# A change to a kernel

A Trainium2 kernel in raw Bass. Each change is traced through the code before it is run; then its result is given, and at the end why.

## The inputs

From the reference program:

~~~python
kernel_name = 'mk_decoder_postln_d1_seqx_r8_180b69'
~~~

The reference program's inputs, by name, type and shape:

~~~text
x: float32 [4, 256, 256]
ctx_2048: float32 [4, 256, 256]
L0_attn_W_K: float32 [16, 128, 256]
L0_attn_W_Q: float32 [16, 128, 256]
L0_attn_W_V: float32 [16, 128, 256]
L0_attn_W_O: float32 [256, 2048]
L0_xattn_q_w: float32 [256, 256]
L0_xattn_q_b: float32 [256]
L0_xattn_k_w: float32 [256, 256]
L0_xattn_k_b: float32 [256]
L0_xattn_v_w: float32 [256, 256]
L0_xattn_v_b: float32 [256]
L0_xattn_k_img_w: float32 [256, 256]
L0_xattn_k_img_b: float32 [256]
L0_xattn_v_img_w: float32 [256, 256]
L0_xattn_v_img_b: float32 [256]
L0_xattn_o_w: float32 [256, 256]
L0_xattn_o_b: float32 [256]
L0_xattn_norm_q_w: float32 [256]
L0_xattn_norm_k_w: float32 [256]
L0_xattn_norm_k_img_w: float32 [256]
L0_ffn_gate_w: float32 [256, 8]
L0_ffn_gate_b: float32 [8]
L0_ffn_w1: float32 [8, 256, 1024]
L0_ffn_b1: float32 [8, 1024]
L0_ffn_w2: float32 [8, 1024, 256]
L0_ffn_b2: float32 [8, 256]
~~~

## The kernel

This version passes the check below. Parts that the changes do not touch are left out, as marked.

~~~python
import concourse.bass as bass
from concourse import mybir
from contextlib import ExitStack
def build_decoder_layer(nc, xT_d, x_d, w_attn_d, ctxT_d, w_x_d, qb_d, kb_d, vb_d, ob_d, nq_d, nk_d,
                        gate_w_d, gate_b_d, w1_d, b1_d, w2_d, b2_d, xs_d, ys_d, out_d):
    f32 = mybir.dt.float32
    f32r = mybir.dt.float32r
    bf16 = mybir.dt.bfloat16
    u32 = mybir.dt.uint32
    i32 = mybir.dt.int32
    ALU = mybir.AluOpType
    ACT = mybir.ActivationFunctionType
    AX = mybir.AxisListType
    P = 128
    D = 256
    DC = D // P
    B = x_d.shape[1] // 2
    TT = x_d.shape[1]
    N = TT * P
    S = N // B
# ... lines 21 to 23 left out
    STEPS = H * B
    XH = 16
    XD = D // XH
    ITEMS = XH * B
    E = w1_d.shape[0]
# ... lines 29 to 31 left out
    XSCALE = float(XD) ** -0.5
    MASKED = 1e10 * SCALE
    LN_EPS = 1e-5
    RMS_EPS = 1e-6
# ... lines 36 to 41 stand in the diff
        def sem(name):
            return ctx.enter_context(nc.semaphore(name))
        def sb(stack, name, shape, dt=f32):
            return stack.enter_context(nc.sbuf_tensor(name, shape, dt))
        acc = sb(ctx, "acc", [P, TT, D])
        ident = sb(ctx, "ident", [P, P])
        stats = sb(ctx, "stats", [P, TT, 6])
        mv = sb(ctx, "mv", [P, TT, 2])
        rstd = sb(ctx, "rstd", [P, TT])
# ... lines 51 to 58 stand in the diff
        qrs = sb(ctx, "qrs", [P, TT])
        ctxT = sb(ctx, "ctxT", [P, DC, N])
        w_x = sb(ctx, "w_x", [P, 4, DC, D])
        rows_bc = sb(ctx, "rows_bc", [P, 5, D])
        vb_col = sb(ctx, "vb_col", [P, DC])
        w1 = [sb(ctx, f"w1_{i}", [P, DC, F]) for i in range(2)]
        w2 = [sb(ctx, f"w2_{i}", [P, FC, D]) for i in range(2)]
        b1 = sb(ctx, "b1", [P, E, FC])
# ... lines 67 to 73 stand in the diff
        top_f = sb(ctx, "top_f", [P, TT, 2])
        w12 = sb(ctx, "w12", [P, TT])
        iota_e = sb(ctx, "iota_e", [P, E])
        iota_slot = sb(ctx, "iota_slot", [P, E])
        first = sb(ctx, "first", [P, TT, E])
        second = sb(ctx, "second", [P, TT, E])
        comb = sb(ctx, "comb", [P, TT, E])
        sel = sb(ctx, "sel", [P, TT + 1, E], bf16)
        before = sb(ctx, "before", [P, P], bf16)
# ... lines 83 to 88 stand in the diff
        tiles_i = sb(ctx, "tiles_i", [P, E], i32)
        tiles_f = sb(ctx, "tiles_f", [P, E])
        zeros_e = sb(ctx, "zeros_e", [P, E])
        cum_f = sb(ctx, "cum_f", [P, E])
        cum_i = sb(ctx, "cum_i", [P, E], i32)
        s1 = ExitStack()
        xT_raw = sb(s1, "xT_raw", [P, DC, N])
        xT_hi = sb(s1, "xT_hi", [P, DC, N], f32r)
        xT_lo = sb(s1, "xT_lo", [P, DC, N], f32r)
# ... lines 98 to 104 left out
        QT = [sb(s1, f"QT{i}", [P, N]) for i in range(2)]
        KT = [sb(s1, f"KT{i}", [P, N]) for i in range(2)]
# ... lines 107 to 113 left out
        z_hi = sb(s1, "z_hi", [P, 2, N], f32r)
        z_lo = sb(s1, "z_lo", [P, 2, N], f32r)
# ... lines 116 to 118 left out
        QA = [sb(s2, f"QA{i}", [P, XH // 2, S], f32r) for i in range(2)]
        QB = [sb(s2, f"QB{i}", [P, XH // 2, S], f32r) for i in range(2)]
        Vd = [sb(s2, f"Vd{i}", [P, 2, XH, P]) for i in range(2)]
        q_tok = sb(s2, "q_tok", [P, TT, D])
# ... lines 123 to 125 left out
        xT1 = sb(s2, "xT1", [P, DC, N])
        XK1 = sb(s2, "XK1", [P, XH // 2, S], f32r)
        XK0 = sb(s2, "XK0", [P, XH // 2, S], f32r)
        XK = [XK0, XK1]
        k_tok = sb(s2, "k_tok", [P, TT, D])
        v_tok = sb(s2, "v_tok", [P, TT, D])
        stack = [sb(s2, f"stack{i}", [P, XH, 4 * XD], f32r) for i in range(2)]
        junk = sb(s2, "junk", [P, D])
        qn = sb(s2, "qn", [P, D])
        kn = sb(s2, "kn", [P, D])
# ... lines 136 to 140 left out
        b2 = sb(s3, "b2", [P, E, D])
        xg = sb(s3, "xg", [P, D])
        xgT = sb(s3, "xgT", [P, DC, P])
        hT = sb(s3, "hT", [P, FC, P])
        ys = sb(s3, "ys", [P, D])
        y_lo = sb(s3, "y_lo", [P, TT, D])
        y_hi = sb(s3, "y_hi", [P, TT, D])
# ... lines 148 to 157 left out
        names = """x_in0 x_in1 acc_in wqk_in0 wqk_in1 wv_in wo_in misc_in
            x0_written slots_zeroed
            zeroed ident_ready mask_ready x_split wqk_hi_ready wqk_split wv_hi_ready wv_split wo_hi_ready wo_split
            qk_done qk_evac v_done v_evac s_done s_masked exp_done rinv_ready p_norm pt_done pt_evac
# ... lines 162 to 173 stand in the diff
            body(0, first_pair=True)
            with eng.Fori(1, PAIRS - 1) as p:
                body(p)
            body(PAIRS - 1, last_pair=True)
        ROUNDS = [(0, TT - 2), (TT - 2, TT)]
        STACK_AT = (6, 7, 8, 9, 11, 12, 13, 14)
        def stack_parts(u, normed):
# ... lines 181 to 188 left out
            whole = normed[:, :].rearrange("p (h d) -> p h d", h=XH).unsqueeze(2).to_broadcast([P, XH, 2, XD])
            return hi, lo, whole
        @block.sync
        def _(sp):
            half = N // 2
            sp.dma_start(xT_raw[:, :, 0:half], xT_d[:, :, 0:half]).then_inc(s["x_in0"], 16)
            sp.dma_start(w_raw[:, 0, :], w_attn_d[0, :, 0, :]).then_inc(s["wqk_in0"], 16)
            sp.dma_start(xT_raw[:, :, half:N], xT_d[:, :, half:N]).then_inc(s["x_in1"], 16)
# ... lines 197 to 209 left out
            for n, row in enumerate((qb_d, kb_d, ob_d, nq_d, nk_d)):
# ... lines 211 to 215 left out
            def next_parts(p):
# ... lines 217 to 222 left out
                sp.dma_start(xs_d[bass.ds(p * N, N), :].rearrange("(a b) d -> a (b d)", a=P),
# ... lines 224 to 256 left out
            for t in range(TT):
                sp.wait_ge(s["out_ready"], t + 1)
                sp.dma_start(out_d[:, t, :], acc[:, t, :]).then_inc(s["out_written"], 16)
            sp.wait_ge(s["out_written"], 16 * TT)
        @block.gpsimd
        def _(pool):
            g = nc.gpsimd
            pool.sem_inc(s["xgt_done"], 1)
            pool.sem_inc(s["h_gelu"], FC)
            pool.sem_inc(s["y_evac"], 1)
# ... lines 267 to 279 left out
            g.memset(sel[:, TT, :], 0.0).then_inc(s["ident_ready"], 1)
# ... lines 281 to 283 left out
            g.iota(iota_slot[:, :], pattern=[[CAP, E]], base=0, channel_multiplier=0,
# ... lines 285 to 287 left out
            g.dma_start(ys_d[0:N, :].rearrange("(a b) d -> a (b d)", a=P),
                        w1[0][:, :, :].rearrange("p c f -> p (c f)")).then_inc(s["y_stored"], 16)
            def split(part, hi, lo, hi_sem, hi_count, done):
                pool.nop(nofuse=True)
                g.tensor_copy(hi[:, :], w_raw[:, part, :]).then_inc(hi_sem, 1)
                pool.wait_ge(hi_sem, hi_count)
                g.tensor_tensor(lo[:, :], w_raw[:, part, :], hi[:, :].bitcast(f32), ALU.subtract).then_inc(done, 1)
            def split_wo(p, first_pair=False):
# ... lines 296 to 298 left out
                split(3, wo_hi, wo_lo, s["wo_hi_ready"], p + 1, s["wo_split"])
            def split_parts(p, first_pair=False, last_pair=False):
                if last_pair:
# ... lines 302 to 305 left out
                split(0, wqk_hi[0], wqk_lo[0], s["wqk_hi_ready"], 2 * p + 1, s["wqk_split"])
                pool.wait_ge(s["wv_in"], 16 * p + 32)
                pool.wait_ge(s["v_done"], TT * p + TT)
                split(2, wv_hi, wv_lo, s["wv_hi_ready"], p + 1, s["wv_split"])
# ... lines 310 to 312 left out
                split(1, wqk_hi[1], wqk_lo[1], s["wqk_hi_ready"], 2 * p + 2, s["wqk_split"])
# ... lines 314 to 319 left out
            for i in range(2):
                g.memset(QA[i][:, :, :].bitcast(f32), 0.0).then_inc(s["qzero_ready"], 1)
                g.memset(QB[i][:, :, :].bitcast(f32), 0.0).then_inc(s["qzero_ready"], 1)
            pool_steps = [0]
            def stepped(ins):
                pool_steps[0] += 1
                ins.then_inc(s["pool_step"], 1)
                pool.wait_ge(s["pool_step"], pool_steps[0])
            def stack_make(u):
# ... lines 329 to 338 stand in the diff
                stepped(g.tensor_tensor(kn[:, :], kn[:, :], rows_bc[:, 4 - k, :], ALU.mult))
                if u >= 2:
                    pool.wait_ge(s["stk_done"], 2 * u - 2)
# ... lines 342 to 347 stand in the diff
            for i in range(2):
                g.memset(Vd[i][:, :, :, :], 0.0).then_inc(s["vzero_ready"], 1)
            pool.wait_ge(s["vzero_ready"], 2)
            def v_blocks(b):
# ... lines 352 to 354 left out
                for kc in range(2):
                    for u in range(2):
                        blocks = Vd[b % 2][:, kc, 8 * u:8 * u + 8, :].rearrange("p h n -> p (h n)")
                        diag = bass.AP(blocks.tensor, blocks.offset, [blocks.ap[0], [P + XD, 8], [1, XD]])
# ... lines 359 to 376 stand in the diff
                for t in range(t0, t1):
                    for k in range(2):
# ... lines 379 to 382 left out
            for e in range(E):
                hi = pool.value_load(cum_i[0:1, e:e + 1], min_val=1, max_val=3 * E)
                if e == E - 1:
                    pool.wait_ge(s["y_stored"], lo * 16 + 16)
                    pool.nop(nofuse=True)
                    for t in range(TT):
                        g.indirect_dma_start(y_lo[:, t, :], None, ys_d,
                                             bass.IndirectOffsetOnAxis(ap=slot_i[:, t, 0:1], axis=0))\
                            .then_inc(s["ylo_in"], 16)
                with pool.Fori(lo, hi) as i:
                    pool.wait_ge(s["y_evac"], i + 2)
                    row = nc.s_assert_within((i - lo) * P + e * CAP, e * CAP, (e + 1) * CAP - P,
                                             skip_runtime_bounds_check_because="an expert has at most CAP tokens")
# ... lines 396 to 406 left out
        def _(pe):
# ... lines 408 to 532 left out
            def stack_half(n):
                u, q = n // 2, n % 2
                pe.wait_ge(s["stack_ready"], u + 1)
                if n < 2:
                    pe.wait_ge(s["v_ready"], TT)
                else:
                    pe.wait_ge(s["stk_evac_act"], stack_reads(n - 2)[0])
                    if n > 2:
                        pe.wait_ge(s["stk_evac_dve"], stack_reads(n - 2)[1])
                for hp in range(4 * q, 4 * q + 4):
                    last = nc.tensor.transpose(ps_stack[q][:, (hp % 4) * P:(hp % 4 + 1) * P],
                                               stack[u % 2][:, 2 * hp:2 * hp + 2, :]
                                               .rearrange("p a n -> p (a n)").bitcast(f32), ident[:, :])
                last.then_inc(s["stk_done"], 1)
# ... lines 547 to 565 left out
            def x_scores(j):
                b, h = j // XH, j % XH
                if h == 0:
                    pe.wait_ge(s["stk_evac_act"], stack_reads(8 * b + 7)[0])
                    pe.wait_ge(s["stk_evac_dve"], stack_reads(8 * b + 7)[1])
# ... lines 571 to 586 left out
            def x_pv(j):
                b, h = j // XH, j % XH
                g = j // 8
                if h == 0:
                    pe.wait_ge(s["vd_ready"], 4 * b + 4)
# ... lines 592 to 601 left out
            def xo_unit(t):
                b = t // 2
                pe.wait_ge(s["xz_evac"], 2 * b + 2)
                pe.wait_ge(s["stk_evac_act"], stack_reads(8 * min(b + 1, B - 1) + 7)[0])
                pe.wait_ge(s["stk_evac_dve"], stack_reads(8 * min(b + 1, B - 1) + 7)[1])
                if b == B - 1:
                    pe.wait_ge(s["rank_read"], 1)
                for c in range(DC):
                    last = mm(ps_stack[t % 2][:, 0:D], xz[b % 2][:, c, (t % 2) * P:(t % 2 + 1) * P], w_x[:, 3, c, :],
                              start=c == 0, stop=c == DC - 1)
                last.then_inc(s["xo_done"], 1)
            def x2t_unit(v):
                pe.wait_ge(s["x2_ready"], 2 * v + 2)
                if v >= 2:
                    pe.wait_ge(s["x2t_evac"], v - 1)
# ... lines 617 to 621 left out
            def gate_unit(r):
                t0, t1 = ROUNDS[r]
                pe.wait_ge(s["x2t_evac"], t1 // 2)
# ... lines 625 to 630 left out
            def rank_unit(r):
                t0, t1 = ROUNDS[r]
                end = t1 + 1 if r else t1
                pe.wait_ge(s["sel_ready"], r + 1)
                out = ps_stack[1]
                out = out[:, 0:(TT + 1) * E].rearrange("p (t e) -> p t e", e=E)
                mm(out[:, t0:end, :], before[:, :], sel[:, t0:end, :],
                   start=True, stop=False)
                for t in range(end - 1):
                    a = max(t + 1, t0)
                    last = mm(out[:, a:end, :], ones_bf[:, :], sel[:, t:t + 1, :].to_broadcast([P, end - a, E]),
                              start=False, stop=t == end - 2)
                last.then_inc(s["rank_done"], 1)
            o_unit(PAIRS - 1, 2)
            pv(PAIRS - 1, 7)
            for t in range(3, TT):
                o_unit(PAIRS - 1, t)
                if t >= 4:
                    stack_half(t - 4)
            for t in range(TT):
                xt_unit(t)
                if 1 <= t < 5:
                    q_unit(t - 1)
            for n in range(4, 8):
                stack_half(n)
            for j in range(ITEMS):
# ... lines 657 to 665 left out
                if b + 1 < B and h in STACK_AT:
                    if h == STACK_AT[0] and b >= 1:
# ... lines 668 to 686 stand in the diff
            xo_unit(TT - 1)
            x2t_unit(TT // 2 - 1)
            gate_unit(1)
            rank_unit(1)
# ... lines 691 to 698 left out
            for e in range(E):
# ... lines 700 to 702 left out
                with pe.Fori(lo, hi) as i:
# ... lines 704 to 712 left out
                    for f in range(FC):
                        pe.wait_ge(s["h_gelu"], i * FC + f + FC + 1)
                        last = mm(bank[5][:, 0:D], hT[:, f, :], w2e[:, f, :], start=f == 0, stop=f == FC - 1)
# ... lines 716 to 718 left out
        def _(act):
            A = nc.scalar.activation
            def qk_evac(p, hh, u):
                act.wait_ge(s["qk_done"], 8 * p + 4 * hh + u + 1)
                dst = (QT if u % 2 == 0 else KT)[hh][:, u // 2 * 512:u // 2 * 512 + 512]
                A(dst, ps_qk[u % 2][:, :], ACT.Copy, scale=1.0 if u % 2 == 0 else -SCALE).then_inc(s["qk_evac"], 1)
            def v_evac(p, t):
                act.wait_ge(s["v_done"], TT * p + t + 1)
                A(V[:, t, :], ps_v[:, 0:D], ACT.Copy).then_inc(s["v_evac"], 1)
            def z_high(p, st):
                hh, b = st // B, st % B
                act.wait_ge(s["pv_done"], 8 * p + st + 1)
                A(z_hi[:, hh, b * S:(b + 1) * S], ps_z[:, 0:S], ACT.Copy).then_inc(s["zhi_ready"], 1)
            def exps(p, st, first_pair):
# ... lines 733 to 736 left out
                A(Pr[buf][:, 0:P], Sm[buf][:, 0:P], ACT.Exp, bias=nmax[buf][:, 0:1], scale=-1.0,
# ... lines 738 to 740 left out
            def k_squares(t):
                act.wait_ge(s["k_ready"], t + 1)
                if t >= 1:
                    act.wait_ge(s["k_ss"], t)
                A(junk[:, :], k_tok[:, t, :], ACT.Square, accum_out=kss[:, t:t + 1]).then_inc(s["k_ss"], 1)
            def xv_evac(t):
                act.wait_ge(s["xv_done"], t + 1)
                A(v_tok[:, t, :], ps_qk[t % 2][:, 0:D], ACT.Copy).then_inc(s["v_ready"], 1)
# ... lines 749 to 775 left out
            def stack_read(n):
                b, k, j, q = n // 8, n // 4 % 2, n // 2 % 2, n % 2
                cols = slice(j * P, (j + 1) * P)
                if k == 0 and q == 1:
                    return
                act.wait_ge(s["stk_done"], n + 1)
                if n == 4:
                    act.wait_ge(s["qzero_ready"], 4)
                dst, rows = (XK, slice(0, P)) if k == 0 else (QA, slice(0, P // 2))
                A(dst[b % 2][rows, 4 * q:4 * q + 4, cols], ps_stack[q][rows, :].rearrange("p (a n) -> p a n", a=4),
                  ACT.Copy).then_inc(s["stk_evac_act"], 1)
            def q_squares(t):
                act.wait_ge(s["q_ready"], t + 1)
                if t >= 1:
                    act.wait_ge(s["q_ss"], t)
                else:
                    act.wait_ge(s["k_ss"], TT)
                A(junk[:, :], q_tok[:, t, :], ACT.Square, accum_out=qss[:, t:t + 1]).then_inc(s["q_ss"], 1)
            def xt_evac(t):
                act.wait_ge(s["xt_done"], t + 1)
                A(xT1[:, :, t * P:(t + 1) * P], ps_s[t % 2][:, 0:D].rearrange("p (c n) -> p c n", c=DC),
                  ACT.Copy).then_inc(s["xt_evac"], 1)
            def x_exps(j):
# ... lines 799 to 801 left out
                for qt in range(2):
                    last = A(xP[j % 3][:, qt, :], ps_s[j % 2][:, qt * S:(qt + 1) * S], ACT.Exp,
                             bias=xnmax[j % 3][:, qt:qt + 1], accum_out=xrsum[j % 3][:, qt:qt + 1])
                last.then_inc(s["xexp_done"], 1)
            def xpt_evac(j):
# ... lines 807 to 809 left out
                A(xPT[j % 2][:, :, :], ps_xt[j % 2][:, :].rearrange("p (a n) -> p a n", a=2), ACT.Copy)\
                    .then_inc(s["xpt_evac"], 1)
            def xz_evac(g):
# ... lines 813 to 816 left out
                A(xz[b % 2][:, g % 2, :], bank[4 + g % 2][:, 0:S], ACT.Identity, bias=vb_col[:, g % 2:g % 2 + 1])\
                    .then_inc(s["xz_evac"], 1)
            def x2t_evac(v):
# ... lines 820 to 838 stand in the diff
                b, h = j // XH, j % XH
                if j >= 2:
                    xpt_evac(j - 2)
                x_exps(j)
                if b == 0 and h in (1, 3, 5, 7):
                    if h == 1:
                        q_squares(2)
                        q_squares(3)
                    q_squares(4 + h // 2)
                if b + 1 < B and h - 1 in STACK_AT:
                    stack_read(8 * (b + 1) + STACK_AT.index(h - 1))
# ... lines 850 to 866 stand in the diff
            for e in range(E):
# ... lines 868 to 873 left out
                with act.Fori(lo, hi) as i:
                    for f in range(FC):
                        act.wait_ge(s["h_done"], i * FC + f + 1)
                        A(hT[:, f, :], bank[f % 4][:, 0:P], ACT.Gelu_apprx_tanh, bias=b1[:, e, f:f + 1])\
# ... lines 878 to 885 stand in the diff
            chain_count = [0]
            def chained(ins):
# ... lines 888 to 902 stand in the diff
                for c in range(DC):
                    chained(v.tensor_copy(xT_hi[:, c, cols], xT_raw[:, c, cols]))
                    v.tensor_tensor(xT_lo[:, c, cols], xT_raw[:, c, cols], xT_hi[:, c, cols].bitcast(f32),
                                    ALU.subtract).then_inc(s["x_split"], 1)
            def split_w(part, hi, lo, done):
                chained(v.tensor_copy(hi[:, :], w_raw[:, part, :]))
                v.tensor_tensor(lo[:, :], w_raw[:, part, :], hi[:, :].bitcast(f32), ALU.subtract).then_inc(done, 1)
            def mask_max(p, st, first_pair):
# ... lines 911 to 915 left out
                for a, z in ((0, P), (P, 384)):
                    last = v.tensor_tensor_reduce(out=Sm[buf][:, a:z], in0=ps_s[buf][:, a:z], in1=mask[:, a:z],
                                                  scale=1.0, scalar=BIG, op0=ALU.add, op1=ALU.min,
# ... lines 919 to 925 left out
            def o_add(p, t, start=False):
# ... lines 927 to 930 left out
                v.tensor_tensor(acc[:, t, :], acc[:, t, :], ps_o[:, 0:D], ALU.add).then_inc(s["o_added"], 1)
            def z_low(p, st):
                hh, b = st // B, st % B
                dve.wait_ge(s["zhi_ready"], 8 * p + st + 1)
                cols = slice(b * S, (b + 1) * S)
                v.tensor_tensor(z_lo[:, hh, cols], ps_z[:, 0:S], z_hi[:, hh, cols].bitcast(f32), ALU.subtract)\
                    .then_inc(s["zlo_ready"], 1)
            def normalise(i, buf):
                dve.wait_ge(s["exp_done"], i + 1)
                v.reciprocal(rinv[buf][:, :], rsum[buf][:, :]).then_inc(s["rinv_ready"], 1)
                dve.wait_ge(s["rinv_ready"], i + 1)
                v.tensor_scalar(Pr[buf][:, 0:P], Pr[buf][:, 0:P], rinv[buf][:, 0:1], None, ALU.mult)
                v.tensor_scalar(Pr[buf][:, P:384], Pr[buf][:, P:384], rinv[buf][:, 1:2], None, ALU.mult)\
                    .then_inc(s["p_norm"], 1)
            def k_add(t):
# ... lines 946 to 948 left out
                v.tensor_tensor(k_tok[:, t, :], ps_v[:, 0:D], rows_bc[:, 1, :], ALU.add).then_inc(s["k_ready"], 1)
            def soften(p, first_pair=False, last_pair=False):
                for st in range(8):
# ... lines 952 to 957 left out
                    if st >= 2 or not first_pair:
# ... lines 959 to 968 stand in the diff
                    if st > 0 or not first_pair:
                        pt_evac(8 * p + st - 1, (st - 1) % 2, fill=first_pair and st < 3)
                    normalise(8 * p + st, st % 2)
# ... lines 972 to 977 stand in the diff
            split_x(1)
# ... lines 979 to 985 left out
            def stack_make(u):
                t = u % 2
                dve.wait_ge(s["stack_ready"], u)
                chained(v.scalar_tensor_tensor(out=qn[:, :], in0=q_tok[:, t, :], scalar=qrs[:, t:t + 1],
                                               in1=rows_bc[:, 3, :], op0=ALU.mult, op1=ALU.mult))
                dve.wait_ge(s["stk_done"], 2 * u - 2)
                hi, lo, whole = stack_parts(u, qn)
                chained(v.tensor_copy(hi, whole))
                v.tensor_tensor(lo, whole, hi.bitcast(f32), ALU.subtract).then_inc(s["stack_ready"], 1)
            def stack_read(n):
                b, k, j, q = n // 8, n // 4 % 2, n // 2 % 2, n % 2
                cols = slice(j * P, (j + 1) * P)
                if k == 0 and q == 0:
                    return
                dve.wait_ge(s["stk_done"], n + 1)
                if n == 4:
                    dve.wait_ge(s["qzero_ready"], 4)
                dst, rows = (XK, slice(0, P)) if k == 0 else (QB, slice(P // 2, P))
                v.tensor_copy(dst[b % 2][rows, 4 * q:4 * q + 4, cols],
                              ps_stack[q][rows, :].rearrange("p (a n) -> p a n", a=4)).then_inc(s["stk_evac_dve"], 1)
            def row_stats(t):
                chained(v.bn_stats(stats[:, t, :], acc[:, t, :]))
                return v.bn_aggr(mv[:, t, :], stats[:, t, :])
            def norm_apply(t, ready):
                v.tensor_scalar(acc[:, t, :], acc[:, t, :], mv[:, t, 0:1], rstd[:, t:t + 1],
                                ALU.subtract, ALU.mult).then_inc(ready, 1)
            def q_add(t):
                dve.wait_ge(s["q_done"], t + 1)
                ps = bank[4 + t % 2] if t < 4 else bank[5]
                v.tensor_tensor(q_tok[:, t, :], ps[:, 0:D], rows_bc[:, 0, :], ALU.add).then_inc(s["q_ready"], 1)
            def x_max(j):
                dve.wait_ge(s["xs_done"], j + 1)
                v.tensor_reduce(xnmax[j % 3][:, :], ps_s[j % 2][:, :].rearrange("p (a n) -> p a n", a=2), AX.X,
                                ALU.max, negate=True).then_inc(s["xmax_ready"], 1)
            def x_normalise(j):
                dve.wait_ge(s["xexp_done"], j + 1)
                v.reciprocal(xrinv[j % 3][:, :], xrsum[j % 3][:, :]).then_inc(s["xrinv_ready"], 1)
                dve.wait_ge(s["xrinv_ready"], j + 1)
                for qt in range(2):
# ... lines 1025 to 1036 stand in the diff
                t0, t1 = ROUNDS[r]
                n = t1 - t0
# ... lines 1039 to 1061 stand in the diff
                n = t1 - t0
                chained(v.tensor_copy(top_f[:, t0:t1, :], top_i[:, t0:t1, 0:2]))
                for k, oneh in enumerate((first, second)):
                    last = v.tensor_tensor(oneh[:, t0:t1, :], iota_e[:, :].unsqueeze(1).to_broadcast([P, n, E]),
                                           over_experts(top_f[:, t0:t1, k], t0, t1), ALU.is_equal)
# ... lines 1067 to 1087 stand in the diff
                if r == 0:
                    last.then_inc(s["rank_read"], 1)
# ... lines 1090 to 1100 stand in the diff
                                        ALU.add, ALU.mult))
# ... lines 1102 to 1115 stand in the diff
                    last = v.bn_stats(stats[:, t, :], acc[:, t, :])
# ... lines 1117 to 1124 stand in the diff
            pt_evac(STEPS - 1, 1)
            z_low(PAIRS - 1, 6)
            o_add(PAIRS - 1, 2)
            z_low(PAIRS - 1, 7)
            for t in range(3, TT):
# ... lines 1130 to 1147 stand in the diff
            q_add(3)
            for n in range(4, 8):
                stack_read(n)
            for j in range(ITEMS):
                b, h = j // XH, j % XH
                x_max(j)
                if j >= 1:
# ... lines 1155 to 1164 stand in the diff
                    xo_add(2 * b - 2)
# ... lines 1166 to 1179 stand in the diff
                        gate_select(0)
# ... lines 1181 to 1203 stand in the diff
            for e in range(E):
                hi = dve.value_load(cum_i[0:1, e:e + 1], min_val=1, max_val=3 * E)
                with dve.Fori(lo, hi) as i:
# ... lines 1207 to 1209 left out
                    v.tensor_tensor(ys[:, :], bank[5][:, 0:D], b2[:, e, :], ALU.add).then_inc(s["y_evac"], 1)
                lo = hi
            for t in range(TT):
                dve.wait_ge(s["ylo_in"], 16 * TT)
                last = v.scalar_tensor_tensor(out=acc[:, t, :], in0=y_lo[:, t, :], scalar=w_lh[:, t, 0:1],
                                              in1=acc[:, t, :], op0=ALU.mult, op1=ALU.add)
            chained(last)
            for g in range(TT // 2):
                pair = (2 * g, 2 * g + 1)
                for t in pair:
                    dve.wait_ge(s[f"yhi_in{t}"], 16)
                    last = v.scalar_tensor_tensor(out=acc[:, t, :], in0=y_hi[:, t, :], scalar=w_lh[:, t, 1:2],
                                                  in1=acc[:, t, :], op0=ALU.mult, op1=ALU.add)
                chained(last)
                for t in pair:
                    last = v.bn_stats(stats[:, t, :], acc[:, t, :])
# ... lines 1226 to 1234 stand in the diff
    import numpy as np
    import concourse.bacc as bacc
    from concourse.bass_utils import run_bass_kernel_spmd
    g = {k: np.asarray(a) for k, a in inputs.items()}
    P = 128
# ... lines 1240 to 1283 left out
~~~

## The check

Each version is built for the chip and then run in the instruction-level simulator with its race detector on. The run must end, and the outputs must be finite and agree with the reference within bounds. A version can fail by a data race, a semaphore race, a deadlock, NaN or inf, wrong values, a read of memory that it has not written, or a refusal by the build. The simulator fills memory that was never written with NaN and refuses most reads of bytes that still belong to an earlier tile. The race detector takes semaphore waits and drains, with what follows from them, as order. Queue order serves between TensorE's matmuls and transposes, except in the row-tile case below; on another engine it does not order a compute instruction's write after an earlier compute instruction's read, whatever the distance. It also counts as data races, when nothing orders them, two engines on one PSUM bank and 32-partition quadrant, reads included; two matmuls from different row tiles of one tiling mode into one bank and quadrant; and two Pool instructions in which different Q7 cores both read or both write the same 16 partitions, the cores being counted from each operand's start partition. A wait on an engine's compute instruction covers its earlier compute instructions. Most reads of SBUF or PSUM bytes last written under another tensor's name are refused, padding included.

## Change 1, to the kernel above

~~~diff
--- before.py
+++ after.py
@@ -36,6 +36,7 @@
     PART = 512
     BIG = 3.0e38
     RSQRT_SEED = 1597463007.0
+    AWAY = 4.0 * E * N
     CAP = N
     ctx = ExitStack()
     with ctx:
@@ -51,8 +52,8 @@
         nt_a = sb(ctx, "nt_a", [P, TT])
         nt_b = sb(ctx, "nt_b", [P, TT])
         nt_c = sb(ctx, "nt_c", [P, TT])
-        sd = sb(ctx, "sd", [P, TT])
         eps_ln = sb(ctx, "eps_ln", [P, 1])
+        eps_rms = sb(ctx, "eps_rms", [P, 1])
         kss = sb(ctx, "kss", [P, TT])
         qss = sb(ctx, "qss", [P, TT])
         krs = sb(ctx, "krs", [P, TT])
@@ -67,7 +68,6 @@
         gate_w = sb(ctx, "gate_w", [P, DC, E])
         gate_b = sb(ctx, "gate_b", [P, E])
         logits = sb(ctx, "logits", [P, TT, E])
-        lmax = sb(ctx, "lmax", [P, TT])
         probs = sb(ctx, "probs", [P, TT, E])
         top = sb(ctx, "top", [P, TT, 8])
         top_i = sb(ctx, "top_i", [P, TT, 8], u32)
@@ -83,6 +83,7 @@
         ones_bf = sb(ctx, "ones_bf", [P, P], bf16)
         slot = sb(ctx, "slot", [P, TT, E])
         slot_t = sb(ctx, "slot_t", [P, TT, E])
+        slot_u = sb(ctx, "slot_u", [P, TT, E])
         slot_lh = sb(ctx, "slot_lh", [P, TT, 2])
         slot_i = sb(ctx, "slot_i", [P, TT, 2], i32)
         w_lh = sb(ctx, "w_lh", [P, TT, 2])
@@ -162,12 +163,12 @@
             pv_done zhi_ready zlo_ready o_done o_added chain
             x1_ready xt_done xt_evac
             xk_done xv_done k_ready k_ss v_ready q_done q_ready q_ss
-            pool_step scales_ready stack_ready stk_done stk_evac_act stk_evac_dve qzero_ready vzero_ready vd_ready
+            pool_step krs_ready stats_ready rstd_ready weights_ready stack_ready stk_done stk_evac_act stk_evac_dve qzero_ready vzero_ready vd_ready
             xs_done xmax_ready xexp_done xrinv_ready xp_norm xpt_done xpt_evac xpv_done xz_evac
             xo_done xbias_ready xo_added
             x2_ready x2t_done x2t_evac g_in g_done sub_ready gexp_done sel_ready rank_done rank_read slots_ready cum_ready
             xs_written w_in0 w_in1 b2_in xg_in xgt_done xgt_ready h_done h_gelu y_done y_evac y_stored
-            ylo_in yhi_in0 yhi_in1 yhi_in2 yhi_in3 yhi_in4 yhi_in5 yhi_in6 yhi_in7 fin_stats fin_sd out_ready out_written""".split()
+            ylo_in yhi_in0 yhi_in1 yhi_in2 yhi_in3 yhi_in4 yhi_in5 yhi_in6 yhi_in7 var_ready root_ready out_ready out_written""".split()
         s = {n: sem(n) for n in names}
         block = ctx.enter_context(nc.Block())
         def pairs_loop(eng, body):
@@ -329,10 +330,7 @@
                 b, k, j = u // 4, u // 2 % 2, u % 2
                 t = 2 * b + j
                 src, r = (k_tok, krs) if k == 0 else (q_tok, qrs)
-                if k == 0:
-                    pool.wait_ge(s["scales_ready"], 1)
-                else:
-                    pool.wait_ge(s["scales_ready"], 3 if t < 4 else 4)
+                pool.wait_ge(s["krs_ready"], 1)
                 if u >= 1:
                     pool.wait_ge(s["stack_ready"], u)
                 stepped(g.tensor_scalar(kn[:, :], src[:, t, :], r[:, t:t + 1], None, ALU.mult))
@@ -342,6 +340,20 @@
                 hi, lo, whole = stack_parts(u, kn)
                 stepped(g.tensor_copy(hi, whole))
                 g.tensor_tensor(lo, whole, hi.bitcast(f32), ALU.subtract).then_inc(s["stack_ready"], 1)
+            def rsqrt(dst, src, scale, eps, a, z):
+                x, xh, y, t = nt_a[:, a:z], nt_c[:, a:z], dst[:, a:z], nt_b[:, a:z]
+                stepped(g.tensor_scalar(x, src, scale, eps, ALU.mult, ALU.add))
+                stepped(g.tensor_scalar(xh, x, -0.5, None, ALU.mult))
+                stepped(g.tensor_scalar(y.bitcast(i32), x.bitcast(i32), -0.5, RSQRT_SEED, ALU.mult, ALU.add))
+                for _ in range(3):
+                    stepped(g.tensor_tensor(t, y, y, ALU.mult))
+                    stepped(g.tensor_tensor(t, t, xh, ALU.mult))
+                    stepped(g.tensor_scalar(t, t, 1.5, None, ALU.add))
+                    stepped(g.tensor_tensor(y, y, t, ALU.mult))
+            def q_scale(a, z):
+                pool.wait_ge(s["q_ss"], z)
+                rsqrt(qrs, qss[:, a:z], 1.0 / D, RMS_EPS, a, z)
+                stepped(g.tensor_scalar(qrs[:, a:z], qrs[:, a:z], XSCALE, None, ALU.mult))
             stack_make(0)
             stack_make(1)
             pool.wait_ge(s["o_added"], STEPS)
@@ -359,18 +371,25 @@
                         src = v_tok[:, 2 * b + kc, u * P:(u + 1) * P].rearrange("p (h d) -> p h d", h=8)
                         g.tensor_copy(diag, src).then_inc(s["vd_ready"], 1)
             v_blocks(0)
-            for u in range(4, 8):
-                stack_make(u)
+            stack_make(4)
+            stack_make(5)
+            q_scale(2, 4)
+            stack_make(6)
+            stack_make(7)
             v_blocks(1)
             pool.wait_ge(s["xt_done"], TT)
             for t in range(TT):
                 g.tensor_tensor(acc[:, t, :], acc[:, t, :], rows_bc[:, 2, :], ALU.add).then_inc(s["xbias_ready"], 1)
+            q_scale(4, TT)
             for b in range(2, B):
                 stack_make(4 * b)
                 stack_make(4 * b + 1)
                 v_blocks(b)
                 stack_make(4 * b + 2)
                 stack_make(4 * b + 3)
+            pool.wait_ge(s["stats_ready"], 1)
+            rsqrt(rstd, mv[:, 0:TT - 2, 1], 1.0, LN_EPS, 0, TT - 2)
+            pool.sem_inc(s["rstd_ready"], 1)
             pool.wait_ge(s["slots_zeroed"], 16 * (2 * E - 1))
             for r, (t0, t1) in enumerate(ROUNDS):
                 pool.wait_ge(s["slots_ready"], r + 1)
@@ -668,19 +687,19 @@
                         pe.wait_ge(s["xo_added"], 2 * b)
                     stack_half(8 * (b + 1) + STACK_AT.index(h))
                 if b == B - 1:
-                    if h == 8:
+                    if h == 9:
                         x2t_unit(0)
-                    if h == 9:
+                    if h == 10:
                         x2t_unit(1)
                         x2t_unit(2)
-                    if h == 11:
+                    if h == 12:
                         gate_unit(0)
                 if j >= 3:
                     x_pv(j - 3)
-            rank_unit(0)
             x_transposes(ITEMS - 2)
             x_pv(ITEMS - 3)
             x_transposes(ITEMS - 1)
+            rank_unit(0)
             x_pv(ITEMS - 2)
             x_pv(ITEMS - 1)
             xo_unit(TT - 2)
@@ -820,19 +839,28 @@
                 act.wait_ge(s["x2t_done"], v + 1)
                 A(xT1[:, :, 2 * v * P:(2 * v + 2) * P].rearrange("p c (t n) -> p t c n", t=2),
                   ps_stack[v % 2][:, :].rearrange("p (t c n) -> p t c n", t=2, c=DC), ACT.Copy).then_inc(s["x2t_evac"], 1)
-            def gate_exp(r):
-                t0, t1 = ROUNDS[r]
-                act.wait_ge(s["sub_ready"], r + 1)
-                A(probs[:, t0:t1, :], logits[:, t0:t1, :], ACT.Exp).then_inc(s["gexp_done"], 1)
+            def gate_exp():
+                act.wait_ge(s["sub_ready"], 1)
+                A(probs[:, :, :], logits[:, :, :], ACT.Exp).then_inc(s["gexp_done"], 1)
+            def norm_root(count, a, z):
+                act.wait_ge(s["var_ready"], count)
+                A(rstd[:, a:z], mv[:, a:z, 1], ACT.Sqrt, bias=eps_ln[:, 0:1]).then_inc(s["root_ready"], 1)
             z_high(PAIRS - 1, 7)
+            act.wait_ge(s["k_ss"], TT)
+            A(krs[:, :], kss[:, :], ACT.Sqrt, scale=1.0 / D, bias=eps_rms[:, 0:1]).then_inc(s["root_ready"], 1)
+            norm_root(1, 0, TT // 2)
             for n in range(4):
                 stack_read(n)
+            norm_root(2, TT // 2, TT)
             act.wait_ge(s["misc_in"], 16 * 8)
             for t in range(TT):
                 xt_evac(t)
                 if t == 2:
                     q_squares(0)
                     q_squares(1)
+                    act.wait_ge(s["q_ss"], 2)
+                    A(qrs[:, 0:2], qss[:, 0:2], ACT.Sqrt, scale=1.0 / D, bias=eps_rms[:, 0:1])\
+                        .then_inc(s["root_ready"], 1)
             for n in range(4, 8):
                 stack_read(n)
             for j in range(ITEMS):
@@ -850,17 +878,16 @@
                 if j >= 10 and (j - 3) % 8 == 7:
                     xz_evac((j - 10) // 8)
                 if b == B - 1:
-                    if h in (9, 10):
-                        x2t_evac(h - 9)
-                    if h == 10:
+                    if h in (10, 11):
+                        x2t_evac(h - 10)
+                    if h == 11:
                         x2t_evac(2)
-                    if h == 12:
-                        gate_exp(0)
             xpt_evac(ITEMS - 2)
             xpt_evac(ITEMS - 1)
             xz_evac(2 * B - 1)
+            norm_root(3, TT - 2, TT)
             x2t_evac(TT // 2 - 1)
-            gate_exp(1)
+            gate_exp()
             act.wait_ge(s["cum_ready"], 1)
             act.wait_ge(s["g_in"], 16 * 3)
             lo = 0
@@ -878,8 +905,7 @@
                             .then_inc(s["h_gelu"], 1)
                 lo = hi
             for g in range(TT // 2):
-                act.wait_ge(s["fin_stats"], g + 1)
-                A(sd[:, 2 * g:2 * g + 2], mv[:, 2 * g:2 * g + 2, 1], ACT.Sqrt, bias=eps_ln[:, 0:1]).then_inc(s["fin_sd"], 1)
+                norm_root(4 + g, 2 * g, 2 * g + 2)
         @block.vector
         def _(dve):
             v = nc.vector
@@ -888,15 +914,9 @@
                 chain_count[0] += 1
                 ins.then_inc(s["chain"], 1)
                 dve.wait_ge(s["chain"], chain_count[0])
-            def rsqrt(dst, src, scale, eps, a, z):
-                x, xh, y, t = nt_a[:, a:z], nt_c[:, a:z], dst[:, a:z], nt_b[:, a:z]
-                chained(v.tensor_scalar(x, src, scale, eps, ALU.mult, ALU.add))
-                v.tensor_scalar(xh, x, -0.5, None, ALU.mult)
-                chained(v.tensor_scalar(y.bitcast(i32), x.bitcast(i32), -0.5, RSQRT_SEED, ALU.mult, ALU.add))
-                for _ in range(3):
-                    chained(v.tensor_tensor(t, y, y, ALU.mult))
-                    chained(v.tensor_tensor(t, t, xh, ALU.mult))
-                    chained(v.scalar_tensor_tensor(out=y, in0=t, scalar=1.5, in1=y, op0=ALU.add, op1=ALU.mult))
+            def inverse(dst, count):
+                dve.wait_ge(s["root_ready"], count)
+                return v.reciprocal(dst, dst)
             def split_x(half):
                 cols = slice(half * 512, (half + 1) * 512)
                 dve.wait_ge(s[f"x_in{half}"], 16)
@@ -959,10 +979,6 @@
                         z_low(*((p, st - 2) if st >= 2 else (p - 1, st + 6)))
                     if last_pair and 2 <= st < 6:
                         k_add(2 * (st - 2))
-                    if last_pair and st == 7:
-                        dve.wait_ge(s["k_ss"], TT)
-                        rsqrt(krs, kss[:, :], 1.0 / D, RMS_EPS, 0, TT)
-                        dve.sem_inc(s["scales_ready"], 1)
                     mask_max(p, st, first_pair)
                     if o_tiles:
                         o_add(*o_tiles[0], start=first_pair)
@@ -972,6 +988,7 @@
                     if last_pair and 2 <= st < 6:
                         k_add(2 * (st - 2) + 1)
             v.memset(eps_ln[:, :], LN_EPS)
+            v.memset(eps_rms[:, :], RMS_EPS)
             split_x(0)
             dve.wait_ge(s["wqk_in0"], 16)
             split_w(0, wqk_hi[0], wqk_lo[0], s["wqk_split"])
@@ -1025,12 +1042,15 @@
                     last = v.tensor_scalar(xP[j % 3][:, qt, :], xP[j % 3][:, qt, :], xrinv[j % 3][:, qt:qt + 1], None,
                                            ALU.mult)
                 last.then_inc(s["xp_norm"], 1)
-            def xo_add(t):
+            def xo_add(t, stats_sem="chain"):
                 dve.wait_ge(s["xo_done"], t + 1)
                 dve.wait_ge(s["xbias_ready"], TT)
                 v.tensor_tensor(acc[:, t, :], acc[:, t, :], ps_stack[t % 2][:, 0:D], ALU.add).then_inc(s["xo_added"], 1)
                 dve.wait_ge(s["xo_added"], t + 1)
-                chained(row_stats(t))
+                if stats_sem == "chain":
+                    chained(row_stats(t))
+                else:
+                    row_stats(t).then_inc(s[stats_sem], 1)
             def over_experts(a, t0, t1):
                 return a.unsqueeze(2).to_broadcast([P, t1 - t0, E])
             def gate_logits(r):
@@ -1039,23 +1059,13 @@
                 dve.wait_ge(s["g_done"], r + 1)
                 chained(v.tensor_tensor(logits[:, t0:t1, :], ps_stack[0][:, t0 * E:t1 * E].rearrange("p (t e) -> p t e", t=n),
                                         gate_b[:, :].unsqueeze(1).to_broadcast([P, n, E]), ALU.add))
-                chained(v.tensor_reduce(lmax[:, t0:t1], logits[:, t0:t1, :], AX.X, ALU.max))
-                v.tensor_tensor(logits[:, t0:t1, :], logits[:, t0:t1, :], over_experts(lmax[:, t0:t1], t0, t1),
-                                ALU.subtract).then_inc(s["sub_ready"], 1)
-            def gate_top(r):
-                t0, t1 = ROUNDS[r]
-                dve.wait_ge(s["gexp_done"], r + 1)
-                chained(v.tensor_reduce(lmax[:, t0:t1], probs[:, t0:t1, :], AX.X, ALU.add))
-                chained(v.reciprocal(lmax[:, t0:t1], lmax[:, t0:t1]))
-                chained(v.tensor_tensor(probs[:, t0:t1, :], probs[:, t0:t1, :], over_experts(lmax[:, t0:t1], t0, t1),
-                                        ALU.mult))
                 for t in range(t0, t1):
-                    last = v.max(top[:, t, :], probs[:, t, :])
+                    last = v.max(top[:, t, :], logits[:, t, :])
                 chained(last)
             def gate_index(r):
                 t0, t1 = ROUNDS[r]
                 for t in range(t0, t1):
-                    last = v.max_index(top_i[:, t, :], top[:, t, :], probs[:, t, :])
+                    last = v.max_index(top_i[:, t, :], top[:, t, :], logits[:, t, :])
                 chained(last)
             def gate_select(r):
                 t0, t1 = ROUNDS[r]
@@ -1067,21 +1077,24 @@
                 chained(last)
                 v.tensor_tensor(sel[:, t0:t1, :], first[:, t0:t1, :], second[:, t0:t1, :], ALU.add)\
                     .then_inc(s["sel_ready"], 1)
-            def gate_weights(r):
-                t0, t1 = ROUNDS[r]
-                chained(v.tensor_tensor(w12[:, t0:t1], top[:, t0:t1, 0], top[:, t0:t1, 1], ALU.add))
-                chained(v.reciprocal(w12[:, t0:t1], w12[:, t0:t1]))
-                for k, oneh in enumerate((first, second)):
-                    last = v.tensor_tensor(oneh[:, t0:t1, :], oneh[:, t0:t1, :], over_experts(top[:, t0:t1, k], t0, t1),
-                                           ALU.mult)
-                chained(last)
-                chained(v.tensor_tensor(comb[:, t0:t1, :], first[:, t0:t1, :], second[:, t0:t1, :], ALU.add))
-                chained(v.tensor_tensor(comb[:, t0:t1, :], comb[:, t0:t1, :], over_experts(w12[:, t0:t1], t0, t1),
-                                        ALU.mult))
+            def over_all(a):
+                return a.unsqueeze(2).to_broadcast([P, TT, E])
+            def gate_shift():
+                v.tensor_tensor(logits[:, :, :], logits[:, :, :], over_all(top[:, :, 0]), ALU.subtract)\
+                    .then_inc(s["sub_ready"], 1)
+            def gate_weights():
+                dve.wait_ge(s["gexp_done"], 1)
+                chained(v.tensor_reduce(w12[:, :], probs[:, :, :], AX.X, ALU.add))
+                chained(v.reciprocal(w12[:, :], w12[:, :]))
+                chained(v.tensor_tensor(probs[:, :, :], probs[:, :, :], over_all(w12[:, :]), ALU.mult))
+                chained(v.tensor_tensor(comb[:, :, :], probs[:, :, :], sel[:, 0:TT, :], ALU.mult))
+                chained(v.tensor_reduce(w12[:, :], comb[:, :, :], AX.X, ALU.add))
+                chained(v.reciprocal(w12[:, :], w12[:, :]))
+                chained(v.tensor_tensor(comb[:, :, :], comb[:, :, :], over_all(w12[:, :]), ALU.mult))
             def slots(r):
                 t0, t1 = ROUNDS[r]
                 n = t1 - t0
-                sl, st = slot[:, t0:t1, :], slot_t[:, t0:t1, :]
+                sl, st, st_hi = slot[:, t0:t1, :], slot_t[:, t0:t1, :], slot_u[:, t0:t1, :]
                 dve.wait_ge(s["rank_done"], r + 1)
                 last = v.tensor_tensor(sl, ps_stack[1][:, t0 * E:t1 * E].rearrange("p (t e) -> p t e", t=n),
                                        iota_slot[:, :].unsqueeze(1).to_broadcast([P, n, E]), ALU.add)
@@ -1090,11 +1103,13 @@
                     dve.wait_ge(s["rank_read"], 1)
                 else:
                     chained(last)
-                chained(v.tensor_scalar(st, sel[:, t0:t1, :], -4.0 * E * CAP, 4.0 * E * CAP, ALU.mult, ALU.add))
-                chained(v.tensor_tensor(st, st, sl, ALU.add))
-                chained(v.tensor_reduce(slot_lh[:, t0:t1, 0], st, AX.X, ALU.min))
-                chained(v.tensor_tensor(st, sl, sel[:, t0:t1, :], ALU.mult))
-                chained(v.tensor_reduce(slot_lh[:, t0:t1, 1], st, AX.X, ALU.max))
+                v.scalar_tensor_tensor(out=st, in0=sel[:, t0:t1, :], scalar=-AWAY, in1=sl, op0=ALU.mult, op1=ALU.add)
+                chained(v.scalar_tensor_tensor(out=st_hi, in0=sel[:, t0:t1, :], scalar=AWAY, in1=sl, op0=ALU.mult,
+                                               op1=ALU.add))
+                v.tensor_reduce(slot_lh[:, t0:t1, 0], st, AX.X, ALU.min)
+                chained(v.tensor_reduce(slot_lh[:, t0:t1, 1], st_hi, AX.X, ALU.max))
+                v.tensor_scalar(slot_lh[:, t0:t1, 0], slot_lh[:, t0:t1, 0], AWAY, None, ALU.add)
+                chained(v.tensor_scalar(slot_lh[:, t0:t1, 1], slot_lh[:, t0:t1, 1], -AWAY, None, ALU.add))
                 v.tensor_copy(slot_i[:, t0:t1, :], slot_lh[:, t0:t1, :]).then_inc(s["slots_ready"], 1)
             def count_tiles():
                 chained(v.tensor_scalar(tiles_i[:, :], ps_stack[1][:, TT * E:(TT + 1) * E], P / 2 - 0.5, 1.0 / P,
@@ -1102,14 +1117,11 @@
                 chained(v.tensor_scalar(tiles_f[:, :], tiles_i[:, :], 1.0, None, ALU.max))
                 chained(v.tensor_tensor_scan(cum_f[:, :], tiles_f[:, :], zeros_e[:, :], 0.0, ALU.add, ALU.add))
                 v.tensor_copy(cum_i[:, :], cum_f[:, :]).then_inc(s["cum_ready"], 1)
-            def slot_weights(r):
-                t0, t1 = ROUNDS[r]
-                st = slot_t[:, t0:t1, :]
+            def slot_weights():
                 for k in range(2):
-                    chained(v.tensor_tensor(st, slot[:, t0:t1, :], over_experts(slot_lh[:, t0:t1, k], t0, t1),
-                                            ALU.is_equal))
-                    chained(v.tensor_tensor(st, st, comb[:, t0:t1, :], ALU.mult))
-                    chained(v.tensor_reduce(w_lh[:, t0:t1, k], st, AX.X, ALU.add))
+                    chained(v.tensor_tensor(slot_t[:, :, :], slot[:, :, :], over_all(slot_lh[:, :, k]), ALU.is_equal))
+                    chained(v.tensor_tensor(slot_t[:, :, :], slot_t[:, :, :], comb[:, :, :], ALU.mult))
+                    chained(v.tensor_reduce(w_lh[:, :, k], slot_t[:, :, :], AX.X, ALU.add))
             def norm_half(g):
                 half = range(g * TT // 2, (g + 1) * TT // 2)
                 for t in half:
@@ -1117,8 +1129,8 @@
                 chained(last)
                 for t in half:
                     last = v.bn_aggr(mv[:, t, :], stats[:, t, :])
-                chained(last)
-                rsqrt(rstd, mv[:, half.start:half.stop, 1], 1.0, LN_EPS, half.start, half.stop)
+                last.then_inc(s["var_ready"], 1)
+                chained(inverse(rstd[:, half.start:half.stop], 2 + g))
                 for t in half:
                     norm_apply(t, s["x1_ready"])
             o_add(PAIRS - 1, 1)
@@ -1130,18 +1142,16 @@
                 o_add(PAIRS - 1, t)
                 if t >= 5:
                     stack_read(t - 5)
+                if t == 5:
+                    inverse(krs[:, :], 1).then_inc(s["krs_ready"], 1)
             dve.wait_ge(s["o_added"], STEPS)
             norm_half(0)
             stack_read(3)
             norm_half(1)
             q_add(0)
             q_add(1)
-            def q_scale(a, z):
-                dve.wait_ge(s["q_ss"], z)
-                rsqrt(qrs, qss[:, a:z], 1.0 / D, RMS_EPS, a, z)
-                chained(v.tensor_scalar(qrs[:, a:z], qrs[:, a:z], XSCALE, None, ALU.mult))
-                dve.sem_inc(s["scales_ready"], 1)
-            q_scale(0, 2)
+            chained(inverse(qrs[:, 0:2], 4))
+            chained(v.tensor_scalar(qrs[:, 0:2], qrs[:, 0:2], XSCALE, None, ALU.mult))
             stack_make(2)
             stack_make(3)
             q_add(2)
@@ -1155,10 +1165,6 @@
                     x_normalise(j - 1)
                 if b == 0 and h in (1, 3, 5, 7):
                     q_add(4 + h // 2)
-                if b == 0 and h == 3:
-                    q_scale(2, 4)
-                if b == 0 and h == 10:
-                    q_scale(4, TT)
                 if b + 1 < B and h - 1 in STACK_AT:
                     stack_read(8 * (b + 1) + STACK_AT.index(h - 1))
                 if b >= 1 and h == 5:
@@ -1166,14 +1172,13 @@
                     xo_add(2 * b - 1)
                 if b == B - 1:
                     if h == 6:
-                        rsqrt(rstd, mv[:, 0:TT - 2, 1], 1.0, LN_EPS, 0, TT - 2)
-                    if h in (7, 8):
-                        for t in range(3 * (h - 7), 3 * (h - 6)):
+                        dve.sem_inc(s["stats_ready"], 1)
+                    if h in (8, 9):
+                        dve.wait_ge(s["rstd_ready"], 1)
+                        for t in range(3 * (h - 8), 3 * (h - 7)):
                             norm_apply(t, s["x2_ready"])
-                    if h == 12:
+                    if h == 13:
                         gate_logits(0)
-                    if h == 13:
-                        gate_top(0)
                     if h == 14:
                         gate_index(0)
                     if h == 15:
@@ -1181,23 +1186,22 @@
             x_normalise(ITEMS - 1)
             slots(0)
             xo_add(TT - 2)
-            xo_add(TT - 1)
-            rsqrt(rstd, mv[:, TT - 2:TT, 1], 1.0, LN_EPS, TT - 2, TT)
+            xo_add(TT - 1, stats_sem="var_ready")
+            chained(inverse(rstd[:, TT - 2:TT], 5))
             norm_apply(TT - 2, s["x2_ready"])
             norm_apply(TT - 1, s["x2_ready"])
             gate_logits(1)
-            gate_top(1)
             gate_index(1)
             gate_select(1)
             slots(1)
             count_tiles()
+            gate_shift()
             def xgt_evac(count_done):
                 dve.wait_ge(s["xgt_done"], count_done)
                 v.tensor_copy(xgT[:, :, :], bank[4][:, 0:D].rearrange("p (c n) -> p c n", c=DC))\
                     .then_inc(s["xgt_ready"], 1)
-            for r in range(2):
-                gate_weights(r)
-                slot_weights(r)
+            gate_weights()
+            slot_weights()
             dve.wait_ge(s["b2_in"], 16)
             xgt_evac(2)
             lo = 0
@@ -1226,9 +1230,8 @@
                 chained(last)
                 for t in pair:
                     last = v.bn_aggr(mv[:, t, :], stats[:, t, :])
-                last.then_inc(s["fin_stats"], 1)
-                dve.wait_ge(s["fin_sd"], g + 1)
-                chained(v.reciprocal(rstd[:, 2 * g:2 * g + 2], sd[:, 2 * g:2 * g + 2]))
+                last.then_inc(s["var_ready"], 1)
+                chained(inverse(rstd[:, 2 * g:2 * g + 2], 6 + g))
                 for t in pair:
                     norm_apply(t, s["out_ready"])
 def kernel(**inputs):
~~~

### Trace

1. Hunks in the diff's order.
   - Constants: `AWAY` is added.
   - SBUF: `sd` and `lmax` go; `eps_rms` and `slot_u` come.
   - Semaphores: `scales_ready`, `fin_stats`, `fin_sd` go; `krs_ready`, `stats_ready`, `rstd_ready`, `weights_ready`, `var_ready`, `root_ready` come.
   - Pool `stack_make`: its wait becomes `krs_ready` 1. Pool gains `rsqrt` and `q_scale`, calls `q_scale(2, 4)` and `q_scale(4, TT)`, and computes `rstd[:, 0:TT-2]`.
   - PE: `x2t_unit` and `gate_unit` come one item later; `rank_unit(0)` moves after `x_transposes(ITEMS - 1)`.
   - ACT: `norm_root`, a Sqrt into `krs`, a Sqrt into `qrs[:, 0:2]`, one `gate_exp()`, later `x2t_evac`.
   - DVE: `inverse` replaces `rsqrt`; the `krs` work leaves `soften`; `eps_rms` memset; `xo_add` gets `stats_sem`; the gate works on logits; slots use `slot_u`; `krs` is inverted at `t == 5` of the o_add loop; `q_scale` calls go; the final norm uses `var_ready` and `root_ready`.

2. New memory names. `eps_rms` is written by `v.memset(eps_rms[:, :], RMS_EPS)` before `split_x(0)`, whose increments of `x_split` feed the matmuls that ACT later evacuates; by the Sqrt into `krs`, after `z_high(PAIRS - 1, 7)` waits on `pv_done`, those bytes are long written. `slot_u` is written by the second `scalar_tensor_tensor`, chained, before its reduce. Both carry their own names. `weights_ready` is never used, which costs one semaphore only; the net growth is three against the 256 on the core, of which some are reserved.

3. Counts of `root_ready`. ACT order: `krs` gives 1, `norm_root(1, ...)` 2, `norm_root(2, ...)` 3, `qrs[:, 0:2]` 4, `norm_root(3, ...)` 5, the final four 6 to 9. DVE waits: `inverse(krs, 1)`, `2 + g` = 2 and 3, 4, 5, `6 + g` = 6 to 9. These agree. `var_ready`: `norm_half(0)` 1, `norm_half(1)` 2, `xo_add(TT - 1)` 3, final 4 to 7; ACT waits 1, 2, 3, `4 + g`. These agree as well. Count agreement does not yet say that the queues can advance.

4. Geometry for the queue trace. `yhi_in0` to `yhi_in7` gives TT = 8, and `q_squares(4 + h // 2)` for h up to 7 ends at tile 7. So `for t in range(3, TT)` runs t = 3, 4, 5, 6, 7 on both PE and DVE.

5. Does the new place of the `krs` inversion let the first stack proceed? PE's queue after `pv(PAIRS - 1, 7)`, unchanged:
   - t = 3: `o_unit(3)`.
   - t = 4: `o_unit(4)`, then `stack_half(0)`.
   - t = 5: `o_unit(5)`, then `stack_half(1)`.
   - t = 6: `o_unit(6)`, then `stack_half(2)`.
   - t = 7: `o_unit(7)`, then `stack_half(3)`.
   `stack_half(0)` has u = 0 and begins `pe.wait_ge(s["stack_ready"], u + 1)`, that is 1. PE's queue blocks there, before `o_unit(5)`.

6. Who gives `stack_ready` 1? Pool's `stack_make(0)`, by its last `tensor_tensor`. That semaphore carries no priming: Pool itself waits `stack_ready` u for u >= 1, and DVE's `stack_make(2)` waits for 2 before adding the third. Pool's `stack_make(0)` now starts with `pool.wait_ge(s["krs_ready"], 1)`.

7. Who gives `krs_ready` 1? Only `if t == 5: inverse(krs[:, :], 1).then_inc(s["krs_ready"], 1)`, on DVE. In that iteration the first line is `o_add(PAIRS - 1, t)` with t = 5, which adds `ps_o[:, 0:D]`, the output of `o_unit(5)`. `stack_read(0)` on DVE returns at once, as k = 0 and q = 0, and does not matter here.

8. Does `o_add(5)` truly wait for `o_unit(5)`? The wait lines of `o_add` (927 to 930) and the body of `o_unit` are left out. The semaphores `o_done` and `o_added` exist, `ps_o` is one buffer with no index, and tile indices run alike on both engines: `o_unit(PAIRS - 1, 2)` before the PE loop, `o_add(PAIRS - 1, 2)` before the DVE loop. A correct base kernel must have `o_add(5)` wait for the matmuls of tile 5, since it reads their result in PSUM. So `o_add(5)` cannot pass before PE issues `o_unit(5)`.

9. The chain closes on itself: PE `stack_half(0)` waits for Pool `stack_make(0)`; Pool waits for DVE's `krs_ready`; DVE waits in `o_add(5)` for PE `o_unit(5)`; `o_unit(5)` stands behind `stack_half(0)`. MATMULs start and complete in program order, as the Trainium skill's PSUM page states, and PE's own wait holds its queue. Formerly `krs` was computed on DVE at st = 7 in `soften`, with `scales_ready` raised before `o_add(3)`, so the ring was open. The increment now sits two o_add tiles too late for PE's order.

10. Is a second ring present? ACT runs `norm_root(1, 0, TT // 2)` before `stack_read(0)`. It waits `var_ready` 1, raised in `norm_half(0)`, after DVE's `dve.wait_ge(s["o_added"], STEPS)`, so after `o_add(7)`, thus after `o_unit(7)`. PE at t = 6 has `stack_half(2)`, which waits `stk_evac_act` for `stack_reads(0)[0]`. `stack_reads` is not printed, but the buffer `ps_stack[0]` was filled by half 0 and its sole reader is ACT's `stack_read(0)`, which now stands behind `norm_root(1, ...)`. This is a second ring: PE at `stack_half(2)`, ACT at `norm_root(1, ...)`, DVE at `o_add(7)`, PE at `o_unit(7)`.

11. Remaining places, briefly. Pool's `rsqrt` steps each pass through `stepped`, which waits for completion, so reads and rereads of `nt_b` and `y` are ordered; its operands are SBUF, so the rule against PSUM on this engine holds. `(t + 1.5) * y` with `t = -0.5 x y^2` is the Newton step, unchanged in value. Pool's read of `mv` follows `stats_ready`, which DVE raises after chained `bn_aggr` results. For slots, chosen entries lie near `slot - AWAY` or `slot + AWAY`; min and max then adding the offset back returns the two slots. Softmax weights use the shift by `top[:, :, 0]`, with `gexp_done` 1 matching the single `gate_exp`. None of these is reached.

12. Weighing. The ring of step 9 is met first and does not depend on timing: the four queue positions are fixed in program order. The ring of step 10 would hold PE even if the first were open. No earlier race or value fault shows, since the first changed work before that point is only the `eps_rms` memset and the `krs` Sqrt. The forecast is that the run stops with PE, Pool and DVE waiting on each other at the end of the self-attention output projection.

Verdict before the run: it deadlocks (chance of passing: 3 in 100).

### Result

The version deadlocked.

~~~text
DeadlockException: Deadlock detected!
simulate(): machine quiescent with 13 timeline(s) still parked — deadlock:
  Core 0: PE waits for PL, PL waits for DVE, DVE waits for PE.
  The program has branches, so an instruction said to be still to come may never run.
  Core 0: PE is stuck at I-2128 (EventSemaphore, just before kernel.py:562): stack_ready (Sem153) is 0 and must be >= 1. PL I-531 (TensorTensor, kernel.py:342) would add 1, but comes 3 instructions after I-525, where PL is stuck; 15 more instructions would add to it.
  Core 0: PL is stuck at I-525 (TensorScalarPtr, kernel.py:336): krs_ready (Sem149) is 0 and must be >= 1. DVE I-5922 (Reciprocal, kernel.py:919) would add 1, but comes 2 instructi
~~~

## Trying a fix

Steps 5 to 9: PE I-2128 wants stack_ready 1, PL I-525 wants krs_ready 1, due from DVE I-5922; the message is cut there. Step 10's ring follows. A third: PE's x2t_unit(2) at h = 10 needs x2t_evac(0), behind xz_evac(6), which likely needs the later x_pv(55).

~~~diff
--- before.py
+++ after.py
@@ -692,4 +692,5 @@
                     if h == 10:
                         x2t_unit(1)
+                    if h == 11:
                         x2t_unit(2)
                     if h == 12:
@@ -849,7 +850,7 @@
             act.wait_ge(s["k_ss"], TT)
             A(krs[:, :], kss[:, :], ACT.Sqrt, scale=1.0 / D, bias=eps_rms[:, 0:1]).then_inc(s["root_ready"], 1)
-            norm_root(1, 0, TT // 2)
             for n in range(4):
                 stack_read(n)
+            norm_root(1, 0, TT // 2)
             norm_root(2, TT // 2, TT)
             act.wait_ge(s["misc_in"], 16 * 8)
@@ -1143,5 +1144,5 @@
                 if t >= 5:
                     stack_read(t - 5)
-                if t == 5:
+                if t == 3:
                     inverse(krs[:, :], 1).then_inc(s["krs_ready"], 1)
             dve.wait_ge(s["o_added"], STEPS)
~~~

At t = 3, DVE needs o_unit(3) and ACT's Sqrt into `krs`, neither of which stands behind stack_half(0). ACT's stack_read(2) needs stk_done 3, given before o_unit(7), so norm_root(1) can follow it with the root_ready counts unchanged. At h = 11, x_pv(55) is already issued, and gate_unit(0) still comes later. The remaining risk is a race or wrong value in the unreached gate, slot and Pool rsqrt code, which traces clean in the printed lines. Chance of passing: 80 in 100.

The patched version passed the check.

The run confirms that the three hunks together let every queue finish with good outputs; none was run alone, and the patched version was not run on a chip. The patch cures the rings by reordering and adds no wait. It gives up part of the change's later place for the `krs` inversion, and `norm_root(1, ...)` now stands behind `stack_read(2)`. The third ring rests on the left-out `xz_evac` wait, which the try marked as likely.

## Why change 1 failed

The deciding rule comes from the code and the message: each queue stops at an unmet wait, so a producer must not stand behind work that needs its own result. Before the change, `krs` was computed in `soften` at st = 7, ahead of the `o_add` calls for tiles 3 to 7, and ACT's `stack_read` calls had no `norm_root` before them.

The same rule covers the likely third ring: before the change `x2t_evac(0)` ran at h == 9, one item before `xz_evac(6)`. A chip would hang too; the Trainium skill's hang page lists an unsatisfiable set of semaphore waits as a usual cause.

The trace in hindsight. The forecast was right, by the reported ring; steps 5 to 9 decided it. One false remark, step 9: "two o_add tiles too late". o_unit(4) precedes `stack_half(0)`, so an inversion after o_add(4) would do: one tile.

Step 8 rested on left-out o_add lines; the message's "DVE waits for PE" agrees with it. Step 10's second ring is sound by the code, though no run showed it alone. The patched version lacks it, as `stack_read(0)` precedes `norm_root(1, ...)`.

A likely third ring was missed by the trace and not run alone: at the last batch's h == 10, ACT's `xz_evac(6)` stands before `x2t_evac(0)`, while PE's `x2t_unit(2)` waited for that evacuation ahead of `x_pv(j - 3)`.

To carry over. When a producer such as `krs` moves later on one engine's queue, walk every consumer's queue and check that nothing the producer waits for stands behind a wait that needs the producer. Repeat this for each other call that was moved, or that a new call now stands ahead of, here `stack_read(0)` behind `norm_root` and `x2t_evac` behind `xz_evac`.
